# A change to a kernel

A Trainium2 kernel in raw Bass. Each change is traced through the code before it is run; then its result is given, and at the end why.

## The inputs

The reference program's inputs, by name, type and shape:

~~~text
L0_attn_x: float32 [4, 1024, 512]
L0_attn_qkv_w: float32 [1536, 512]
L0_attn_qkv_norm_w: float32 [512]
L0_attn_proj_w: float32 [512, 512]
L0_attn_proj_norm_w: float32 [512]
L0_attn_norm_w: float32 [512]
L0_attn_s: float32 [16]
L0_ffn_w_gate: float32 [2048, 512]
L0_ffn_w_up: float32 [2048, 512]
L0_ffn_w_down: float32 [512, 2048]
~~~

## The kernel

This version passes the check below. Parts that the changes do not touch are left out, as marked.

~~~python
import numpy as np
import concourse.bass as bass
from concourse import mybir
F32, F16, U32, I32 = mybir.dt.float32, mybir.dt.float16, mybir.dt.uint32, mybir.dt.int32
ALU = mybir.AluOpType
ACT = mybir.ActivationFunctionType
AX = mybir.AxisListType
P = 128
D = 512
KT = D // P
HEADS, HD = 16, 32
HPG = P // HD
GROUPS = HEADS // HPG
BATCH, SEQ = 4, 1024
TOK = BATCH * SEQ
BLK = 512
TPB = BLK // P
BPB = SEQ // BLK
NBLK = TOK // BLK
HALF = 2 * P
HID = 2048
HT = HID // P
NQ = 4
HPQ = HT // NQ
STEPS = 2 * GROUPS
SMALL = 280
LN_EPS, RMS_EPS, OUT_EPS = 1e-5, float(np.finfo(np.float32).eps), 1e-6
MAGIC = 1.5 * 2.0 ** 23
LEAST = 1e-12
X_SCALE = 2.0 ** 10
H_SCALE = 2.0 ** 9
QKV_SCALE = 2.0 ** -4
SCORE_SCALE = 2.0 ** -20
QL_SCALE = 2.0 ** -24
OUT_UNIT = 2.0 ** 32
class Count:
    def __init__(self, nc, name, per, before=0):
        self.sem, self.per, self.before = nc.alloc_semaphore(name), per, before
    def at(self, blk, k):
        if isinstance(blk, int):
            return self.before + self.per * blk + k
        return blk * self.per + (self.before + k)
# ... lines 43 to 46 left out
        after, last = s == GROUPS, s + 1 == STEPS
# ... lines 48 to 61 left out
DVE_KINDS = ("Q", "K", "V", "KT", "KV", "SC", "O", "ZT", "PJ", "D", "TX", "TH", "NA", "NR", "ST", "XN", "U", "WA", "WT", "RD",
             "HX", "FT", "QN", "SS", "SO", "HD", "WN")
def halves_late(seq):
    out, kept = [], []
    def needs(it, low):
        if it[0] == "U" or low[0] == "SL" and it[0] == "SC" or low == ("SL", *it[1:]):
            return True
        return low[0] == "UL" and it[0] == "D" and low[1] < HPQ * (it[1] + 1)
# ... lines 70 to 78 left out
TILES = [[(kind, h) for h in range(HPQ * q, HPQ * (q + 1)) for kind in ("G", "U")] for q in range(NQ)]
DOWN = [[("D", q, c) for c in range(TPB)] for q in range(NQ)]
def mix(q):
    return [x for n in range(TPB) for x in (*TILES[q][2 * n:2 * n + 2], DOWN[q - 1][n])]
def schedule():
    last = STEPS - 1
    return halves_late(attention(iter(TILES[0] + mix(1) + mix(2) + TILES[3] + DOWN[2] + DOWN[3]),
                                 lambda s: (1, 1, 1, 1, int(s < last)), 2))
def first_schedule():
    quarters = lambda kind, n: [(kind, n, i) for i in range(4)]
    hidden = lambda n: [(kind, n, i) for i in range(4) for kind in ("WH", "WC")]
    at = {
        ("G", 0): [("EL", 0), ("S4", 0), *quarters("WA", 0), ("N4", 0), ("SA", 0), ("WT", 0), ("FX", 0), ("FX", 1),
                   *quarters("WA", 1), ("FX", 2), ("FX", 3), ("EM", 0), ("MS", 0), ("WT", 1), *hidden(0), ("WL", 2),
                   *hidden(1), ("WL", 3), ("SA", 1)],
        ("U", 0): [("QN", 0)],
        ("G", 1): [("SA", 2)],
        ("U", 1): [("SA", 3), *quarters("WA", 2), ("SS", 0)],
        ("G", 2): [("WT", 2), ("SO", 0), *quarters("WA", 3)],
        ("U", 2): [*hidden(2), ("RD", 0), ("WL", 4)],
        ("G", 3): [("WT", 3), ("UM", 0), ("RD", 1)],
        ("U", 3): [*hidden(3), ("UM", 1), ("WL", 5), ("RD", 2)],
        ("G", 4): [("HX", 0), ("HX", 1), ("RD", 3)],
        ("U", 4): [("HX", 2), ("HX", 3), ("UM", 2), *quarters("WA", 4)],
        ("G", 5): [("FT", 0), ("FT", 1), ("SA", 4)],
        ("U", 5): [("FT", 2), ("FT", 3), ("UM", 3), ("TB", 0)],
        ("G", 6): [("WT", 4), *hidden(4), ("WL", 6)],
        ("U", 6): [("SO", 1), ("RD", 4), ("HD", 0), ("WN", 0)],
        ("G", 7): [*quarters("WA", 5)],
        ("U", 7): [("UM", 4)],
    }
    rest = ("-", 0)
    later = []
    for n in range(5, len(PIECES)):
        later += [*quarters("WA", n) * (n > 5), rest, rest, ("WT", n), rest, *hidden(n), ("WL", n + 2)]
    later = iter([x for x in later if x[1] < len(PIECES)])
    fill = iter(TILES[0] + TILES[1] + DOWN[0] + TILES[2] + DOWN[1] + TILES[3] + DOWN[2] + DOWN[3])
    seq = [next(fill) for _ in range(16)]
    out = [x for it in seq for x in at.pop(it, []) + [it]]
    for it in attention(fill, lambda s: (0, 1, 1, int(s == STEPS - 1), 1), 0):
        out.append(it)
        for unit in later:
            out.append(unit)
            if unit[0] not in ("WH", "WL"):
                break
    out = halves_late([it for it in out if it != rest])
    assert not at, at
    for q in range(NQ):
        for kind, it in (("gate", ("G", HPQ * q)), ("up", ("U", HPQ * q)), ("down", ("D", q, 0))):
            assert out.index(("WC", PIECES.index((kind, q)), 3)) < out.index(it), (kind, q)
    return out
PIECES = [("gate", 0), ("up", 0), ("gate", 1), ("up", 1), ("down", 0), ("gate", 2), ("up", 2), ("down", 1),
          ("gate", 3), ("up", 3), ("down", 2), ("down", 3)]
SEQUENCE = schedule()
SEQUENCE_0 = first_schedule()
POOL_TERNARY = 2
DVE_PIECES = 2
FIRST_HEADS = 3
FIRST = {"TX": "FX", "TH": "FT"}
N_SHARED = 4
def y_adds(blk):
    return [it for it in (SEQUENCE_0 if isinstance(blk, int) else SEQUENCE) if it[0] in ("D", "PJ")]
def pooled(blk):
    kinds = ("V", "Q", "K", "KT", "KV", "ZT", "PJ", "TX", "TH", "D", "FX", "FT", "WT", "SO")
    return [it for it in (SEQUENCE_0 if isinstance(blk, int) else SEQUENCE) if it[0] in kinds]
assert len(pooled(None)) % N_SHARED == 0
assert pooled(0)[-N_SHARED:] == pooled(None)[-N_SHARED:] and y_adds(0)[-N_SHARED:] == y_adds(None)[-N_SHARED:]
def build(nc, x, qkv_t, proj_t, gate_t, up_t, down_t, qn_w, on_w, pn_w, s_row, s_part, out):
    def sb(name, shape, dt):
        return nc.alloc_sbuf_tensor(name, shape, dt)
# ... lines 149 to 167 left out
    k_parts = sb("k_parts", [P, 2, HALF], F16)
    q_stack, k_stack = (sb(n, [3 * HD, HPG, HALF], F16) for n in ("q_stack", "k_stack"))
    ql = sb("ql", [P, 2, HALF], F32)
    kl = sb("kl", [P, HALF], F32)
# ... lines 172 to 186 left out
    mask = sb("mask", [P, HEADS, P], F32)
    lam_q = sb("lam_q", [P, GROUPS, P], F32)
    lam_k = sb("lam_k", [P, GROUPS, P], F32)
# ... lines 190 to 195 left out
    def table(*shape):
        start = used[0]
        used[0] += int(np.prod(shape))
        assert used[0] <= SMALL
        flat = small[:, start:used[0]]
        return flat if len(shape) == 1 else flat.rearrange("p (a b) -> p a b", a=shape[0])
# ... lines 202 to 223 left out
    banks = [nc.alloc_psum_tensor(f"bank{n}", [P, 512], F32) for n in range(8)]
    b_gate, b_up, b_sc, b_o = banks[0], banks[1], banks[2], banks[3]
    shared = banks[4:8]
    def bank_of(it, blk):
        order = pooled(blk)
        key = (FIRST[it[0]], it[1]) if ahead(blk) and it[0] in FIRST else it
        return shared[(order.index(key) - len(order)) % N_SHARED]
    def ahead(blk):
        return isinstance(blk, int) and blk < 0
    C = lambda name, per, before=0: Count(nc, name, per, before)
# ... lines 234 to 244 left out
    po = {k: C("pool_" + k, n, b) for k, n, b in (("RS", 2, 0), ("R", 2, 0))}
    ld_x = [C(f"ld_x{n}", 32) for n in range(2)]
    ld_y, st_y = C("ld_y", 16), C("st_y", 64, 16)
    stacked = {k: C("stacked_" + k, 3 * 16 * STEPS) for k in ("Q", "K")}
    def sem(name):
        return nc.alloc_semaphore(name)
    ld_qn, ld_on, ld_first = sem("ld_qn"), sem("ld_on"), [sem(f"ld_first{c}") for c in range(TPB)]
    ld_tab, ld_proj = sem("ld_tab"), sem("ld_proj")
    ld_qkv = [sem(f"ld_qkv{n}") for n in range(KT)]
    ld_piece = [sem(f"ld_piece{n}") for n in range(2)]
    s_ident, s_pool, s_arg, s_exp, s_mask, s_tab = (sem(n) for n in (
        "ident", "pool_chain", "exponents", "exp", "masked", "tables"))
    s_pro, s_sum, s_tern, s_red, s_scale, s_whi, s_ones, s_abs, s_clip = (sem(n) for n in (
        "pro_chain", "beta_sum", "ternary", "piece_max", "piece_scale", "piece_hi",
        "beta_total", "beta_part", "clipped"))
    s_inverse, s_clip_pool, s_total = sem("beta_inverse"), sem("clipped_pool"), sem("beta_read")
    s_spread, s_allmax = sem("piece_max_spread"), sem("piece_max_read")
    s_var0, s_rs0 = sem("first_variance"), sem("first_scale")
    s_wlo = {"dve": sem("piece_lo_dve"), "pool": sem("piece_lo_pool")}
    dram = {"gate": gate_t, "up": up_t, "down": down_t}
    def slot(n):
        return stage[:, n % 2, :, :]
    def piece_parts(n, i):
        kind, q = PIECES[n]
        if kind == "down":
            return [w[:, HPQ * q + i, :] for w in wd]
        h = HPQ * q + i
        return [w[:, :, P * h:P * (h + 1)] for w in (wg if kind == "gate" else wu)]
    def piece_raw(n, i):
        return slot(n)[:, i, :] if PIECES[n][0] == "down" else slot(n)[:, :, P * i:P * (i + 1)]
    def cut(n, quarters=4):
        if n < DVE_PIECES:
            return s_wlo["dve"], 4 * n + quarters
        return s_wlo["pool"], 4 * (n - DVE_PIECES) + quarters
    def raw(c):
        if c < KT:
            w = wd[1 - c // 2][:, :, :].rearrange("p i n -> p (i n)").bitcast(F32)
            return w[:, 3 * D * (c % 2):3 * D * (c % 2 + 1)], wq[:, c, :]
        return arena[:, 6144:8192], wp[:, :, :].rearrange("p k n -> p (k n)")
    def x_tile(blk, c):
        return x_late[:, c % 2, :] if ahead(blk) and c >= 2 else xin[:, c % 2, :]
    def shared_free(it, blk):
# ... lines 287 to 293 left out
        kind, k = other[0], other[1] + 1
        if kind == "WT":
            return s_allmax, k
        if kind == "SO":
            return s_total, k
        if kind in ("FX", "FT"):
            cnt = ve["TX" if kind == "FX" else "TH"]
            return cnt.sem, cnt.at(-1, k)
        if kind in ("D", "PJ"):
# ... lines 303 to 305 left out
        return cnt.sem, cnt.at(blk, k - (cnt.per if wrapped else 0))
    def tensor_item(e, it, blk):
        kind = it[0]
        if kind in ("V", "Q", "K", "KT", "KV", "ZT", "PJ", "TX", "TH", "D"):
            free = shared_free(it, blk)
            if free:
                e.wait_ge(*free)
            bank = bank_of(it, blk)
        def products(dst, lhs, rhs, start=True, stop=True):
            for n, (a, b) in enumerate(zip(lhs, rhs)):
                last = e.matmul(dst, a, b, start=start and n == 0, stop=stop and n == len(lhs) - 1)
            return last
        if kind == "V":
            c = it[1]
            if c == 0 and isinstance(blk, int):
                e.wait_ge(s_tern, KT)
            e.wait_ge(ve["TH"].sem, ve["TH"].at(blk, c + 1 - 4))
            t = slice(P * c, P * (c + 1))
            products(bank[:, :], [ht[n][:, k, t] for k in range(KT) for n in range(2)],
                     [wq[:, k, 2 * D:3 * D] for k in range(KT) for n in range(2)]).then_inc(pe["V"].sem, 1)
        elif kind in ("Q", "K"):
            s = it[1]
            a, j = divmod(s, GROUPS)
            if (kind, s) == ("Q", 0) and isinstance(blk, int):
                e.wait_ge(s_tern, KT)
            e.wait_ge(ve["TH"].sem, ve["TH"].at(blk, 2 * a + 2 - 4))
            f = (D if kind == "K" else 0) + P * j
            products(bank[:, 0:HALF], [wq[:, k, f:f + P] for k in range(KT) for n in range(2)],
                     [ht[n][:, k, HALF * a:HALF * (a + 1)] for k in range(KT) for n in range(2)])\
                .then_inc(pe[kind].sem, 1)
        elif kind == "KT":
            s = it[1]
            e.wait_ge(ve["K"].sem, ve["K"].at(blk, s + 1))
            for c in range(2):
                last = e.transpose(bank[:, P * c:P * (c + 1)], kl[:, P * c:P * (c + 1)], ident[:, :])
            last.then_inc(pe["KT"].sem, 1)
        elif kind == "SC":
            _, s, c = it
            e.wait_ge(ve["K"].sem, ve["K"].at(blk, s + 1))
            e.wait_ge(stacked["Q"].sem, stacked["Q"].at(blk, 48 * (s + 1)))
# ... lines 346 to 354 left out
            e.wait_ge(ve["KT"].sem, ve["KT"].at(blk, s + 1))
# ... lines 356 to 361 left out
        elif kind == "O":
# ... lines 363 to 372 left out
            for h in range(HPG):
                f = slice(P * j + HD * h, P * j + HD * (h + 1))
                last = products(b_o[:, P * c + HD * h:P * c + HD * (h + 1)],
                                [smp[0][:, h, :], smp[0][:, h, :], smp[1][:, h, :]],
                                [v[n][:, c, f] for n in (0, 1, 0)], start=False, stop=h == HPG - 1)
            last.then_inc(pe["O"].sem, 1)
        elif kind == "ZT":
            c = it[1]
            e.wait_ge(ve["ZN"].sem, ve["ZN"].at(blk, c + 1))
            for k in range(KT):
                last = e.transpose(bank[:, P * k:P * (k + 1)], o[:, c % 2, P * k:P * (k + 1)], ident[:, :])
            last.then_inc(pe["ZT"].sem, 1)
        elif kind == "PJ":
            c = it[1]
            if c == 0 and isinstance(blk, int):
                e.wait_ge(s_tern, KT + 1)
            e.wait_ge(ve["Z"].sem, ve["Z"].at(blk, c + 1))
            products(bank[:, :], [z[n][:, k, :] for k in range(KT) for n in range(2)],
                     [wp[:, k, :] for k in range(KT) for n in range(2)]).then_inc(pe["PJ"].sem, 1)
        elif kind in ("TX", "TH"):
            c = it[1]
            made = ve["XN" if kind == "TX" else "H"]
            e.wait_ge(made.sem, made.at(blk, c + 1))
            for k in range(KT):
                last = e.transpose(bank[:, P * k:P * (k + 1)], x_tile(blk, c)[:, P * k:P * (k + 1)], ident[:, :])
            last.then_inc(pe[kind].sem, 1)
        elif kind in ("G", "U"):
            h = it[1]
            if (kind, h) == ("G", 0):
                e.wait_ge(ve["TX"].sem, ve["TX"].at(blk, 0))
            if isinstance(blk, int):
                e.wait_ge(*cut(PIECES.index(("gate" if kind == "G" else "up", h // HPQ)), h % HPQ + 1))
            t = slice(P * h, P * (h + 1))
            w, bank, free = (wg, b_gate, ac["SILU"]) if kind == "G" else (wu, b_up, ve["GT"])
# ... lines 407 to 409 left out
        elif kind == "D":
            _, q, c = it
            e.wait_ge(ve["GL"].sem, ve["GL"].at(blk, HPQ * (q + 1)))
            if c == 0 and isinstance(blk, int):
                e.wait_ge(*cut(PIECES.index(("down", q))))
            g, t = gated[q % 2], slice(P * c, P * (c + 1))
            products(bank[:, :], [g[n][:, i, t] for i in range(HPQ) for n in (0, 0, 1)],
                     [wd[n][:, HPQ * q + i, :] for i in range(HPQ) for n in (0, 1, 0)]).then_inc(pe["D"].sem, 1)
    def scalar_item(e, it, blk):
        kind = it[0]
        if kind == "V":
            e.wait_ge(pe["V"].sem, pe["V"].at(blk, it[1] + 1))
            e.activation(v[0][:, it[1] % 2, :], bank_of(it, blk)[:, :], ACT.Copy, scale=QKV_SCALE).then_inc(ac["V"].sem, 1)
        elif kind in ("Q", "K"):
            parts = q_parts if kind == "Q" else k_parts
            e.wait_ge(pe[kind].sem, pe[kind].at(blk, it[1] + 1))
            if it[1] or not isinstance(blk, int):
                e.wait_ge(stacked[kind].sem, stacked[kind].at(blk, 48 * it[1]))
            e.activation(parts[:, 0, :], bank_of(it, blk)[:, 0:HALF], ACT.Copy, scale=QKV_SCALE).then_inc(ac[kind].sem, 1)
        elif kind == "KT":
            e.wait_ge(pe["KT"].sem, pe["KT"].at(blk, it[1] + 1))
            e.activation(kt[0], bank_of(it, blk)[:, 0:HALF], ACT.Copy).then_inc(ac["KT"].sem, 1)
        elif kind == "SC":
            _, s, c = it
            e.wait_ge(ve["SM"].sem, ve["SM"].at(blk, 2 * s + c + 1))
            e.activation(smp[0][:, :, :], sm[:, :, :], ACT.Copy).then_inc(ac["SM"].sem, 1)
        elif kind == "NA":
            c = it[1]
# ... lines 438 to 441 left out
        elif kind == "ZT":
            c = it[1]
            e.wait_ge(pe["ZT"].sem, pe["ZT"].at(blk, c + 1))
            e.activation(z[0][:, :, :], bank_of(it, blk)[:, :].rearrange("p (k t) -> p k t", k=KT), ACT.Copy)\
                .then_inc(ac["Z"].sem, 1)
        elif kind in ("TX", "TH"):
            c = it[1]
            dst, scale = (xt, X_SCALE) if kind == "TX" else (ht, 1.0)
            e.wait_ge(pe[kind].sem, pe[kind].at(blk, c + 1))
            e.activation(dst[0][:, :, P * c:P * (c + 1)], bank_of(it, blk)[:, :].rearrange("p (k t) -> p k t", k=KT),
                         ACT.Copy, scale=scale).then_inc(ac[kind].sem, 1)
        elif kind == "G":
            h = it[1]
            q = h // HPQ
            e.wait_ge(pe["G"].sem, pe["G"].at(blk, h + 1))
            e.wait_ge(ve["GL"].sem, ve["GL"].at(blk, h))
            e.activation(sg[:, :], b_gate[:, :], ACT.Silu, scale=sgate[:, q:q + 1]).then_inc(ac["SILU"].sem, 1)
        elif kind == "U":
            h = it[1]
            q = h // HPQ
            e.wait_ge(ve["GT"].sem, ve["GT"].at(blk, h + 1))
            e.activation(gated[q % 2][0][:, h % HPQ, :], sg[:, :], ACT.Copy).then_inc(ac["GH"].sem, 1)
    chain = [0]
    def vector_item(e, it, blk):
        kind = it[0]
        def lo(dst, src, scale, hi, ready, k):
            e.wait_ge(ready.sem, ready.at(blk, k))
            if scale == 1.0:
                return e.tensor_tensor(dst, src, hi, ALU.subtract)
            return e.scalar_tensor_tensor(out=dst, in0=src, scalar=scale, in1=hi, op0=ALU.mult, op1=ALU.subtract)
        def link(ins):
            chain[0] += 1
            ins.then_inc(ve["CHAIN"].sem, 1)
            e.wait_ge(ve["CHAIN"].sem, ve["CHAIN"].at(blk, chain[0]))
        if kind == "V":
            c = it[1] % 2
            lo(v[1][:, c, :], bank_of(it, blk)[:, :], QKV_SCALE, v[0][:, c, :], ac["V"], it[1] + 1).then_inc(ve["V"].sem, 1)
        elif kind == "Q":
            s = it[1]
            b = bank_of(it, blk)
            lo(q_parts[:, 1, :], b[:, 0:HALF], QKV_SCALE, q_parts[:, 0, :], ac["Q"], s + 1)\
                .then_inc(ve["QL"].sem, 1)
            e.tensor_tensor(ql[:, s % 2, :].rearrange("p (c t) -> p c t", c=2),
                            b[:, 0:HALF].rearrange("p (c t) -> p c t", c=2),
                            lam_q[:, s % GROUPS, :].unsqueeze(1).to_broadcast([P, 2, P]), ALU.mult)\
                .then_inc(ve["Q"].sem, 1)
        elif kind == "K":
            s = it[1]
            b = bank_of(it, blk)
            lo(k_parts[:, 1, :], b[:, 0:HALF], QKV_SCALE, k_parts[:, 0, :], ac["K"], s + 1)\
                .then_inc(ve["KL"].sem, 1)
            e.tensor_tensor(kl[:, :].rearrange("p (c t) -> p c t", c=2),
                            b[:, 0:HALF].rearrange("p (c t) -> p c t", c=2),
                            lam_k[:, s % GROUPS, :].unsqueeze(1).to_broadcast([P, 2, P]), ALU.mult)\
                .then_inc(ve["K"].sem, 1)
        elif kind == "KT":
            s = it[1]
            lo(kt[1], bank_of(it, blk)[:, 0:HALF], 1.0, kt[0], ac["KT"], s + 1).then_inc(ve["KT"].sem, 1)
        elif kind == "SC":
# ... lines 501 to 503 left out
            e.tensor_tensor(sm[:, :, :], b_sc[:, :].rearrange("p (h t) -> p h t", h=HPG),
                            mask[:, HPG * j:HPG * (j + 1), :], ALU.mult).then_inc(ve["SM"].sem, 1)
        elif kind == "SL":
            _, s, c = it
# ... lines 508 to 515 left out
                                   op0=ALU.mult, op1=ALU.mult).then_inc(ve["KVM"].sem, 1)
            e.wait_ge(ve["KVM"].sem, ve["KVM"].at(blk, s + 1))
            e.scalar_tensor_tensor(out=state1[:, :], in0=state[:, a, j, :], scalar=part[:, 4, j:j + 1],
                                   in1=kvm[:, 0, :], op0=ALU.mult, op1=ALU.add).then_inc(ve["S1"].sem, 1)
            e.wait_ge(ve["S1"].sem, ve["S1"].at(blk, s + 1))
            e.scalar_tensor_tensor(out=state[:, 1 - a, j, :], in0=state1[:, :], scalar=part[:, 4, j:j + 1],
                                   in1=kvm[:, 1, :], op0=ALU.mult, op1=ALU.add).then_inc(ve["S2"].sem, 1)
        elif kind == "O":
            _, s, c = it
            if c == 0:
                return
            a, j = divmod(s, GROUPS)
            e.wait_ge(pe["O"].sem, pe["O"].at(blk, 2 * s + 2))
            e.wait_ge(pe["ZT"].sem, pe["ZT"].at(blk, 2 * a))
            if s == 0 and isinstance(blk, int):
                e.wait_ge(s_tern, KT + 1)
            e.tensor_tensor(o[:, :, P * j:P * (j + 1)].rearrange("p c (h d) -> p c h d", h=HPG),
                            b_o[:, 0:HALF].rearrange("p (c h d) -> p c h d", c=2, h=HPG),
                            head[:, 3, HPG * j:HPG * (j + 1)].unsqueeze(1).unsqueeze(3).to_broadcast([P, 2, HPG, HD]),
                            ALU.mult).then_inc(ve["OUT"].sem, 1)
        elif kind == "NA":
            c = it[1]
            e.wait_ge(ac["SQ"].sem, ac["SQ"].at(blk, c + 1))
            e.tensor_tensor_reduce(out=osq[:, :], in0=osq[:, :], in1=on2_b[:, :], scale=1.0, scalar=0.0,
                                   op0=ALU.mult, op1=ALU.add, accum_out=nrm[:, 1, c % 2:c % 2 + 1])\
                .then_inc(ve["SUM"].sem, 1)
        elif kind == "NR":
            a = it[1]
            e.wait_ge(ve["SUM"].sem, ve["SUM"].at(blk, 2 * a + 2))
            link(e.tensor_scalar(nrm[:, 2, :], nrm[:, 0, :], RMS_EPS / D, RMS_EPS * OUT_EPS, ALU.mult, ALU.add))
            e.scalar_tensor_tensor(out=nrm[:, 3, :], in0=nrm[:, 1, :], scalar=1.0 / D, in1=nrm[:, 2, :],
                                   op0=ALU.mult, op1=ALU.add).then_inc(ve["U"].sem, 1)
# ... lines 548 to 555 left out
        elif kind in ("PJ", "D"):
# ... lines 557 to 579 left out
        elif kind == "XN":
            p = it[1]
            e.wait_ge(po["RS"].sem, po["RS"].at(blk, p + 1))
            for c in range(2):
                t = x_tile(blk, 2 * p + c)
                e.tensor_scalar(t, t, mv[:, c, 0:1], rs[:, 0, c:c + 1],
                                ALU.subtract, ALU.mult).then_inc(ve["XN"].sem, 1)
        elif kind == "TX":
            c = it[1]
# ... lines 589 to 602 left out
            e.wait_ge(pe["U"].sem, pe["U"].at(blk, h + 1))
# ... lines 604 to 611 left out
    def pool_item(e, it, blk):
        if it[0] == "ST":
            e.wait_ge(ve["VAR"].sem, ve["VAR"].at(blk, it[1] + 1))
            e.tensor_tensor(rs[:, :, :], var_ab[:, 0:2, :], mhalf[:, :].rearrange("p (a b) -> p a b", a=2), ALU.pow)\
                .then_inc(po["RS"].sem, 1)
        elif it[0] == "NR":
            e.wait_ge(ve["U"].sem, ve["U"].at(blk, it[1] + 1))
            e.tensor_tensor(nrm[:, 4, :], nrm[:, 3, :], mhalf[:, 0:2], ALU.pow).then_inc(po["R"].sem, 1)
    def rows(start, n):
        return slice(start, start + n) if isinstance(start, int) else bass.ds(start, n)
    def stack_item(e, it, blk):
        kind, s = it
        parts, stack, hi_at, lo_at = ((q_parts, q_stack, (0, 2), 1) if kind == "Q" else (k_parts, k_stack, (0, 1), 2))
        e.wait_ge(ac[kind].sem, ac[kind].at(blk, s + 1))
        for g in hi_at:
            e.dma_start(stack[HD * g:HD * (g + 1), :, :], parts[:, 0, :]).then_inc(stacked[kind].sem, 16)
        e.wait_ge(ve[kind + "L"].sem, ve[kind + "L"].at(blk, s + 1))
        e.dma_start(stack[HD * lo_at:HD * (lo_at + 1), :, :], parts[:, 1, :]).then_inc(stacked[kind].sem, 16)
    def load_x(e, blk, row, c):
        if ahead(blk):
            e.dma_start(x_tile(blk, c), x[rows(row + P * c, P), :]).then_inc(ld_first[c], 16)
            return
        e.wait_ge(pe["TH"].sem, pe["TH"].at(blk, c - 1))
        e.dma_start(xin[:, c % 2, :], x[rows(row + P * c, P), :]).then_inc(ld_x[c % 2].sem, 16)
    def blocks(e, body):
        body(0)
        with e.Fori(1, NBLK) as blk:
            body(blk)
    with nc.Block() as block:
        @block.sync
        def _(e):
# ... lines 643 to 645 left out
            def load_piece(n):
                kind, q = PIECES[n]
                if n >= 2:
                    e.wait_ge(*cut(n - 2))
                e.dma_start(slot(n), dram[kind][q, :, :, :]).then_inc(ld_piece[n % 2], 16)
            load_piece(0)
            for c in range(KT):
                e.dma_start(raw(c)[0], qkv_t[:, 1536 * c:1536 * (c + 1)]).then_inc(ld_qkv[c], 16)
                if c == 0:
                    load_piece(1)
            e.dma_start(qn_b[:, :], qn_w.partition_broadcast(P)).then_inc(ld_qn, 16)
            e.dma_start(raw(KT)[0], proj_t).then_inc(ld_proj, 16)
            e.dma_start(on2_b[:, :], on_w.partition_broadcast(P)).then_inc(ld_on, 16)
            e.dma_start(op_b[:, :], pn_w.partition_broadcast(P)).then_inc(ld_on, 16)
            def body(blk):
                row = (blk + 1) % NBLK * BLK
                adds = y_adds(blk)
                for it in SEQUENCE_0 if isinstance(blk, int) else SEQUENCE:
# ... lines 664 to 674 left out
                    elif it in adds and all(i[-1] != it[-1] for i in adds[adds.index(it) + 1:]):
                        c = it[-1]
                        e.wait_ge(ve["Y"].sem, ve["Y"].at(blk, adds.index(it) + 1))
                        e.dma_start(out[rows(blk * BLK + P * c, P), :], y[:, c, :]).then_inc(st_y.sem, 16)
                    elif kind == "WL":
                        load_piece(n)
            blocks(e, body)
            e.wait_ge(st_y.sem, st_y.at(NBLK, 0))
        @block.gpsimd
        def _(e):
            done = [0]
            def link(ins):
                done[0] += 1
                ins.then_inc(s_pool, 1)
                e.wait_ge(s_pool, done[0])
# ... lines 690 to 696 left out
            link(e.iota(sm[:, 1, :].bitcast(I32), [[1, P]], base=0, channel_multiplier=0))
            link(e.tensor_scalar(ramp_diff, sm[:, 0, :].bitcast(I32), 0.0, None, ALU.max))
            e.tensor_scalar(ramp_back, sm[:, 1, :].bitcast(I32), -1.0, float(P), ALU.mult, ALU.add)
            e.tensor_copy(ramp, sm[:, 1, :].bitcast(I32))
            e.wait_ge(ld_tab, 32)
            e.tensor_scalar(head[:, 0, :], sr[:, :], -1.0, None, ALU.mult)
            e.tensor_scalar(part[:, 0, :], sp[:, :], -1.0, None, ALU.mult)
            e.tensor_scalar(head[:, 1, :], sr[:, :], 0.0, float(P - 1), ALU.min, ALU.mult)
            e.tensor_scalar(part[:, 1, :], sp[:, :], 0.0, float(P - 1), ALU.min, ALU.mult)
            e.tensor_scalar(part[:, 2, :], sp[:, :], 0.0, float(P), ALU.min, ALU.mult).then_inc(s_arg, 1)
            e.wait_ge(s_arg, 1)
            def mask_exponent(h):
                return e.tensor_scalar(mask[:, h, :], ramp_diff, head[:, 0, h:h + 1], head[:, 1, h:h + 1],
                                       ALU.mult, ALU.add)
            for h in range(FIRST_HEADS):
                mask_exponent(h)
            def first_item(it):
                kind, n = it[:2]
                if kind == "S4":
                    e.wait_ge(s_var0, 1)
                    e.tensor_tensor(rs_0, var_0[:, 0:2, :], mhalf_0.rearrange("p (a c) -> p a c", a=2), ALU.pow)\
                        .then_inc(s_rs0, 1)
                    for h in range(FIRST_HEADS, HEADS):
                        last = mask_exponent(h)
                    last.then_inc(s_arg, 1)
                    e.memset(state[:, 0, :, :], 0.0)
                    for m in range(NBLK):
                        bound = 0.0 if m % BPB == 0 else float(np.finfo(np.float32).max)
                        e.memset(keep[:, 0, m:m + 1], -bound)
                        e.memset(keep[:, 1, m:m + 1], bound)
                elif kind == "RD" and n >= POOL_TERNARY:
                    w = raw(n)[0]
                    e.wait_ge(s_inverse, 1 if n < KT else 2)
                    link(e.tensor_scalar(w, w, beta[:, 4:5] if n < KT else beta[:, 5:6], MAGIC, ALU.mult, ALU.add))
                    e.tensor_scalar(w, w, MAGIC + 1.0, MAGIC - 1.0, ALU.min, ALU.max).then_inc(s_clip_pool, 1)
                elif kind == "MS":
                    e.wait_ge(s_exp, 2)
                    e.affine_select(out=mask[:, :, :], in_=mask[:, :, :], compare_op=ALU.is_ge, fill=0.0, base=0,
                                    pattern=[[0, HEADS], [1, P]], channel_multiplier=-1).then_inc(s_mask, 1)
                elif kind == "WC" and n >= DVE_PIECES:
                    i = it[2]
                    e.wait_ge(s_whi, 4 * n + i + 1)
                    hi_part, lo_part = piece_parts(n, i)
                    e.tensor_tensor(lo_part, piece_raw(n, i), hi_part, ALU.subtract).then_inc(cut(n)[0], 1)
            def body(blk):
                for it in SEQUENCE_0 if isinstance(blk, int) else SEQUENCE:
                    first_item(it)
                    pool_item(e, it, blk)
            blocks(e, body)
        @block.scalar
        def _(e):
            e.sem_inc(ac["SILU"].sem, ac["SILU"].before)
            for dst, src in ((sr[:, :], s_row.partition_broadcast(P)), (sp[:, :], s_part)):
                e.dma_start(dst, src).then_inc(ld_tab, 16)
            def first_item(it):
                kind, n = it[:2]
                if kind == "FX":
                    scalar_item(e, ("TX", n), -1)
                elif kind == "FT":
                    scalar_item(e, ("TH", n), -1)
                elif kind == "SA":
                    src, dst = raw(n)
                    e.wait_ge(ld_qkv[n] if n < KT else ld_proj, 16)
                    e.activation(dst, src, ACT.Abs, accum_out=beta[:, 12 + n:13 + n] if n < KT else beta[:, 1:2])\
                        .then_inc(s_abs, 1)
                elif kind == "UM":
                    src, dst = raw(n)
                    e.wait_ge(*((s_clip, n + 1) if n < POOL_TERNARY else (s_clip_pool, n + 1 - POOL_TERNARY)))
                    e.activation(dst, src, ACT.Copy, bias=-MAGIC).then_inc(s_tern, 1)
                elif kind == "EL":
                    e.wait_ge(s_arg, 1)
                    for j in range(GROUPS):
                        e.activation(lam_q[:, j, :], ramp, ACT.Exp, scale=part[:, 0, j:j + 1], bias=part[:, 1, j:j + 1])
                        e.activation(lam_k[:, j, :], ramp_back, ACT.Exp, scale=part[:, 0, j:j + 1],
                                     bias=part[:, 2, j:j + 1])
                    e.activation(head[:, 2, :], head[:, 1, :], ACT.Exp, scale=-1.0)
                    e.activation(part[:, 4, :], part[:, 0, :], ACT.Exp, scale=float(P))
                    e.activation(part[:, 5, :], part[:, 2, :], ACT.Exp, scale=-1.0).then_inc(s_exp, 1)
                elif kind == "EM":
                    e.wait_ge(s_arg, 2)
                    e.activation(mask[:, :, :], mask[:, :, :], ACT.Exp).then_inc(s_exp, 1)
                elif kind == "TB":
                    e.wait_ge(s_exp, 2)
                    e.activation(lam_q[:, :, :], lam_q[:, :, :], ACT.Copy, scale=QL_SCALE)
                    e.activation(lam_k[:, :, :], lam_k[:, :, :], ACT.Copy, scale=QKV_SCALE).then_inc(s_tab, 1)
                    e.wait_ge(s_mask, 1)
                    e.activation(mask[:, :, :], mask[:, :, :], ACT.Copy, scale=SCORE_SCALE).then_inc(s_tab, 1)
                elif kind == "WH":
                    i = it[2]
                    e.wait_ge(s_scale, n + 1)
                    last = e.activation(piece_parts(n, i)[0], piece_raw(n, i), ACT.Copy, scale=ws[:, n:n + 1])
                    if n >= DVE_PIECES:
                        last = e.activation(piece_raw(n, i), piece_raw(n, i), ACT.Copy, scale=ws[:, n:n + 1])
                    last.then_inc(s_whi, 1)
            def body(blk):
                for it in SEQUENCE_0 if isinstance(blk, int) else SEQUENCE:
                    first_item(it)
                    scalar_item(e, it, blk)
            blocks(e, body)
        @block.tensor
        def _(e):
            e.sem_inc(pe["ZT"].sem, pe["ZT"].before)
            e.wait_ge(s_ident, 2)
            def first_item(it):
                kind, n = it
                if kind == "FX":
                    tensor_item(e, ("TX", n), -1)
                elif kind == "FT":
                    tensor_item(e, ("TH", n), -1)
                elif kind in ("WT", "SO"):
                    free = shared_free(it, 0)
                    if free:
                        e.wait_ge(*free)
                    bank = bank_of(it, 0)
                    if kind == "WT":
                        e.wait_ge(s_red, n + 1)
                        e.transpose(bank[:, 0:P], pm[:, n:n + 1].to_broadcast([P, P]), ident[:, :]).then_inc(s_spread, 1)
# ... lines 814 to 817 left out
            def body(blk):
                for it in SEQUENCE_0 if isinstance(blk, int) else SEQUENCE:
                    if it[0] in ("FX", "FT", "WT", "SO"):
                        first_item(it)
                    else:
                        tensor_item(e, it, blk)
            blocks(e, body)
        @block.vector
        def _(e):
            done = [0]
            def link(ins):
                done[0] += 1
                ins.then_inc(s_pro, 1)
                e.wait_ge(s_pro, done[0])
# ... lines 832 to 834 left out
            e.tensor_copy(diag[:, :].rearrange("p (h d) -> p h d", h=HPG),
                          pm4[:, :].unsqueeze(2).to_broadcast([P, HPG, HD]))
            for name in ("Q", "K", "KT", "KVM", "SM", "OUT", "SUM", "Z", "Y", "GT", "GL"):
                e.sem_inc(ve[name].sem, ve[name].before)
            def power(a, b):
                link(e.tensor_scalar(am[:, a:b], am[:, a:b], LEAST, None, ALU.max))
                link(e.tensor_scalar(p2[:, a:b].bitcast(U32), am[:, a:b].bitcast(U32), 0x7F800000, None, ALU.bitwise_and))
                link(e.reciprocal(ip[:, a:b], p2[:, a:b]))
            def first_item(it):
# ... lines 844 to 856 left out
                elif kind == "N4":
                    e.wait_ge(s_rs0, 1)
                    for c in range(TPB):
                        t = x_tile(-1, c)
                        e.tensor_scalar(t, t, mv_0[:, c, 0:1], rs_0[:, 0, c:c + 1],
                                        ALU.subtract, ALU.mult).then_inc(ve["XN"].sem, 1)
                elif kind == "FX":
                    vector_item(e, ("TX", n), -1)
                elif kind == "FT":
                    vector_item(e, ("TH", n), -1)
                elif kind == "QN":
                    e.wait_ge(ld_qn, 16)
                    link(e.tensor_reduce(am[:, 12:13], qn_b[:, :], axis=AX.X, op=ALU.max, apply_absolute_value=True))
                    power(12, 13)
                    link(e.tensor_scalar(qn_b[:, :], qn_b[:, :], ip[:, 12:13], H_SCALE, ALU.mult, ALU.mult))
                elif kind == "HX":
                    e.wait_ge(pe["TX"].sem, pe["TX"].at(-1, n + 1))
                    t = x_tile(-1, n)
                    e.scalar_tensor_tensor(out=t, in0=t, scalar=rs_0[:, 1, n:n + 1], in1=qn_b[:, :],
                                           op0=ALU.mult, op1=ALU.mult).then_inc(ve["H"].sem, 1)
                elif kind == "SS":
                    e.wait_ge(s_abs, KT)
                    e.tensor_reduce(beta[:, 0:1], beta[:, 12:16], axis=AX.X, op=ALU.add).then_inc(s_sum, 1)
                elif kind == "SO":
                    e.wait_ge(s_ones, n + 1)
                    e.tensor_scalar(beta[:, 2 + n:3 + n], bank_of(it, 0)[:, 0:1], 1.0 / ((3 - 2 * n) * D * D), 1e-5,
                                    ALU.mult, ALU.max).then_inc(s_total, 1)
                    e.wait_ge(s_total, n + 1)
                    e.reciprocal(beta[:, 4 + n:5 + n], beta[:, 2 + n:3 + n]).then_inc(s_inverse, 1)
                elif kind == "RD" and n < POOL_TERNARY:
                    w = raw(n)[0]
                    e.wait_ge(s_inverse, 1)
                    link(e.tensor_scalar(w, w, beta[:, 4:5], MAGIC, ALU.mult, ALU.add))
                    e.tensor_scalar(w, w, MAGIC + 1.0, MAGIC - 1.0, ALU.min, ALU.max).then_inc(s_clip, 1)
                elif kind == "HD":
                    link(e.tensor_scalar(beta[:, 6:7], beta[:, 2:3], p2[:, 12:13], 1.0 / H_SCALE, ALU.mult, ALU.mult))
                    link(e.tensor_scalar(beta[:, 7:8], beta[:, 6:7], beta[:, 6:7], OUT_UNIT * HD ** -0.5,
                                         ALU.mult, ALU.mult))
                    e.wait_ge(s_exp, 2)
                    link(e.tensor_scalar(head[:, 3, :], head[:, 2, :], beta[:, 6:7], beta[:, 7:8], ALU.mult, ALU.mult))
                    e.wait_ge(s_tab, 2)
                elif kind == "WN":
                    e.wait_ge(ld_on, 32)
                    link(e.tensor_reduce(am[:, 13:14], op_b[:, :], axis=AX.X, op=ALU.max, apply_absolute_value=True))
                    power(13, 14)
                    link(e.tensor_tensor(op_b[:, :], op_b[:, :], on2_b[:, :], ALU.mult))
                    e.tensor_scalar(op_b[:, :], op_b[:, :], ip[:, 13:14], H_SCALE, ALU.mult, ALU.mult)
                    e.tensor_tensor(on2_b[:, :], on2_b[:, :], on2_b[:, :], ALU.mult)
                    link(e.tensor_scalar(beta[:, 8:9], beta[:, 3:4], p2[:, 13:14], 1.0 / H_SCALE, ALU.mult, ALU.mult))
                elif kind == "WA":
                    i = it[2]
                    e.wait_ge(ld_piece[n % 2], 16 * (n // 2 + 1))
                    if n and i == 0:
                        e.wait_ge(s_red, n)
                    last = e.tensor_reduce(pm4[:, i:i + 1], slot(n)[:, i, :], axis=AX.X, op=ALU.max,
                                           apply_absolute_value=True)
                    if i == 3:
                        link(last)
                        e.tensor_reduce(pm[:, n:n + 1], pm4[:, :], axis=AX.X, op=ALU.max).then_inc(s_red, 1)
                elif kind == "WT":
                    what, q = PIECES[n]
                    e.wait_ge(s_spread, n + 1)
                    e.tensor_reduce(am[:, n:n + 1], bank_of(it, 0)[:, 0:P], axis=AX.X, op=ALU.max).then_inc(s_allmax, 1)
                    e.wait_ge(s_allmax, n + 1)
                    power(n, n + 1)
                    if what == "gate":
                        e.tensor_scalar(sgate[:, q:q + 1], p2[:, n:n + 1], 2.0 ** -24, None, ALU.mult)
                        e.tensor_scalar(cu[:, q:q + 1], ip[:, n:n + 1], 2.0 ** -29, None, ALU.mult)
                    if what == "down":
                        g, u = PIECES.index(("gate", q)), PIECES.index(("up", q))
                        link(e.tensor_scalar(cd[:, q:q + 1], p2[:, g:g + 1], p2[:, u:u + 1], None, ALU.mult))
                        e.tensor_scalar(cd[:, q:q + 1], cd[:, q:q + 1], p2[:, n:n + 1], 2.0 ** -9, ALU.mult, ALU.mult)
                    e.tensor_scalar(ws[:, n:n + 1], ip[:, n:n + 1], 2.0 ** 14, None, ALU.mult).then_inc(s_scale, 1)
                elif kind == "WC" and n < DVE_PIECES:
# ... lines 931 to 933 left out
                    e.scalar_tensor_tensor(out=lo_part, in0=piece_raw(n, i), scalar=ws[:, n:n + 1], in1=hi_part,
                                           op0=ALU.mult, op1=ALU.subtract).then_inc(cut(n)[0], 1)
            def body(blk):
                chain[0] = 0
                if not isinstance(blk, int):
                    e.wait_ge(ve["S2"].sem, ve["S2"].at(blk, 0))
                    e.tensor_scalar(state[:, 0, :, :].rearrange("p j n -> p (j n)"),
                                    state[:, 0, :, :].rearrange("p j n -> p (j n)"),
                                    keep[:, 0, bass.ds(blk, 1)], keep[:, 1, bass.ds(blk, 1)], ALU.max, ALU.min)\
                        .then_inc(ve["KEEP"].sem, 1)
                    e.wait_ge(ve["KEEP"].sem, ve["KEEP"].at(blk, 0))
# ... lines 945 to 949 left out
def kernel(L0_attn_x, L0_attn_qkv_w, L0_attn_qkv_norm_w, L0_attn_proj_w, L0_attn_proj_norm_w,
# ... lines 951 to 953 left out
    def a(t):
        return np.asarray(t)
    by_dim = a(L0_attn_qkv_w).reshape(3, GROUPS, HPG, HD, D)
    qkv = np.concatenate([by_dim[:2].transpose(0, 1, 3, 2, 4).reshape(2 * D, D), by_dim[2].reshape(D, D)])
    hidden = lambda w: a(w).T.reshape(KT, P, NQ, HID // NQ).transpose(2, 1, 0, 3)
    arrays = {
# ... lines 960 to 967 left out
        "s_part": np.tile(a(L0_attn_s).reshape(GROUPS, HPG).T, (HD, 1)),
# ... lines 969 to 971 left out
    aps = [nc.dram_tensor(n, t.shape, mybir.dt.from_np(t.dtype), kind="ExternalInput").ap() for n, t in arrays.items()]
    out = nc.dram_tensor("out", (TOK, D), F32, kind="ExternalOutput").ap()
# ... lines 974 to 977 left out
~~~

## The check

Each version is built for the chip and then run in the instruction-level simulator with its race detector on. The run must end, and the outputs must be finite and agree with the reference within bounds. A version can fail by a data race, a semaphore race, a deadlock, NaN or inf, wrong values, a read of memory that it has not written, or a refusal by the build. The simulator fills memory that was never written with NaN and refuses most reads of bytes that still belong to an earlier tile.

## Change 1, to the kernel above

~~~diff
--- before.py
+++ after.py
@@ -99,13 +99,13 @@
         ("G", 3): [("WT", 3), ("UM", 0), ("RD", 1)],
         ("U", 3): [*hidden(3), ("UM", 1), ("WL", 5), ("RD", 2)],
         ("G", 4): [("HX", 0), ("HX", 1), ("RD", 3)],
-        ("U", 4): [("HX", 2), ("HX", 3), ("UM", 2), *quarters("WA", 4)],
+        ("U", 4): [("HX", 2), ("HX", 3), *quarters("WA", 4)],
         ("G", 5): [("FT", 0), ("FT", 1), ("SA", 4)],
-        ("U", 5): [("FT", 2), ("FT", 3), ("UM", 3), ("TB", 0)],
+        ("U", 5): [("FT", 2), ("FT", 3)],
         ("G", 6): [("WT", 4), *hidden(4), ("WL", 6)],
         ("U", 6): [("SO", 1), ("RD", 4), ("HD", 0), ("WN", 0)],
         ("G", 7): [*quarters("WA", 5)],
-        ("U", 7): [("UM", 4)],
+        ("U", 7): [],
     }
     rest = ("-", 0)
     later = []
@@ -257,7 +257,7 @@
     s_pro, s_sum, s_tern, s_red, s_scale, s_whi, s_ones, s_abs, s_clip = (sem(n) for n in (
         "pro_chain", "beta_sum", "ternary", "piece_max", "piece_scale", "piece_hi",
         "beta_total", "beta_part", "clipped"))
-    s_inverse, s_clip_pool, s_total = sem("beta_inverse"), sem("clipped_pool"), sem("beta_read")
+    s_inverse, s_tern_pool, s_total = sem("beta_inverse"), sem("ternary_pool"), sem("beta_read")
     s_spread, s_allmax = sem("piece_max_spread"), sem("piece_max_read")
     s_var0, s_rs0 = sem("first_variance"), sem("first_scale")
     s_wlo = {"dve": sem("piece_lo_dve"), "pool": sem("piece_lo_pool")}
@@ -318,7 +318,8 @@
         if kind == "V":
             c = it[1]
             if c == 0 and isinstance(blk, int):
-                e.wait_ge(s_tern, KT)
+                e.wait_ge(s_tern, POOL_TERNARY)
+                e.wait_ge(s_tern_pool, KT - POOL_TERNARY)
             e.wait_ge(ve["TH"].sem, ve["TH"].at(blk, c + 1 - 4))
             t = slice(P * c, P * (c + 1))
             products(bank[:, :], [ht[n][:, k, t] for k in range(KT) for n in range(2)],
@@ -327,7 +328,8 @@
             s = it[1]
             a, j = divmod(s, GROUPS)
             if (kind, s) == ("Q", 0) and isinstance(blk, int):
-                e.wait_ge(s_tern, KT)
+                e.wait_ge(s_tern, POOL_TERNARY)
+                e.wait_ge(s_tern_pool, KT - POOL_TERNARY)
             e.wait_ge(ve["TH"].sem, ve["TH"].at(blk, 2 * a + 2 - 4))
             f = (D if kind == "K" else 0) + P * j
             products(bank[:, 0:HALF], [wq[:, k, f:f + P] for k in range(KT) for n in range(2)],
@@ -385,7 +387,7 @@
         elif kind == "PJ":
             c = it[1]
             if c == 0 and isinstance(blk, int):
-                e.wait_ge(s_tern, KT + 1)
+                e.wait_ge(s_tern_pool, KT + 1 - POOL_TERNARY)
             e.wait_ge(ve["Z"].sem, ve["Z"].at(blk, c + 1))
             products(bank[:, :], [z[n][:, k, :] for k in range(KT) for n in range(2)],
                      [wp[:, k, :] for k in range(KT) for n in range(2)]).then_inc(pe["PJ"].sem, 1)
@@ -528,7 +530,7 @@
             e.wait_ge(pe["O"].sem, pe["O"].at(blk, 2 * s + 2))
             e.wait_ge(pe["ZT"].sem, pe["ZT"].at(blk, 2 * a))
             if s == 0 and isinstance(blk, int):
-                e.wait_ge(s_tern, KT + 1)
+                e.wait_ge(s_tern_pool, KT + 1 - POOL_TERNARY)
             e.tensor_tensor(o[:, :, P * j:P * (j + 1)].rearrange("p c (h d) -> p c h d", h=HPG),
                             b_o[:, 0:HALF].rearrange("p (c h d) -> p c h d", c=2, h=HPG),
                             head[:, 3, HPG * j:HPG * (j + 1)].unsqueeze(1).unsqueeze(3).to_broadcast([P, 2, HPG, HD]),
@@ -728,11 +730,16 @@
                     w = raw(n)[0]
                     e.wait_ge(s_inverse, 1 if n < KT else 2)
                     link(e.tensor_scalar(w, w, beta[:, 4:5] if n < KT else beta[:, 5:6], MAGIC, ALU.mult, ALU.add))
-                    e.tensor_scalar(w, w, MAGIC + 1.0, MAGIC - 1.0, ALU.min, ALU.max).then_inc(s_clip_pool, 1)
+                    link(e.tensor_scalar(w, w, MAGIC + 1.0, MAGIC - 1.0, ALU.min, ALU.max))
+                    e.tensor_scalar(raw(n)[1], w, MAGIC, 1.0, ALU.subtract, ALU.mult).then_inc(s_tern_pool, 1)
                 elif kind == "MS":
                     e.wait_ge(s_exp, 2)
                     e.affine_select(out=mask[:, :, :], in_=mask[:, :, :], compare_op=ALU.is_ge, fill=0.0, base=0,
                                     pattern=[[0, HEADS], [1, P]], channel_multiplier=-1).then_inc(s_mask, 1)
+                    e.tensor_scalar(lam_q[:, :, :], lam_q[:, :, :], QL_SCALE, 1.0, ALU.mult, ALU.mult)
+                    e.tensor_scalar(lam_k[:, :, :], lam_k[:, :, :], QKV_SCALE, 1.0, ALU.mult, ALU.mult)
+                    e.wait_ge(s_mask, 1)
+                    e.tensor_scalar(mask[:, :, :], mask[:, :, :], SCORE_SCALE, 1.0, ALU.mult, ALU.mult).then_inc(s_tab, 1)
                 elif kind == "WC" and n >= DVE_PIECES:
                     i = it[2]
                     e.wait_ge(s_whi, 4 * n + i + 1)
@@ -761,7 +768,7 @@
                         .then_inc(s_abs, 1)
                 elif kind == "UM":
                     src, dst = raw(n)
-                    e.wait_ge(*((s_clip, n + 1) if n < POOL_TERNARY else (s_clip_pool, n + 1 - POOL_TERNARY)))
+                    e.wait_ge(s_clip, n + 1)
                     e.activation(dst, src, ACT.Copy, bias=-MAGIC).then_inc(s_tern, 1)
                 elif kind == "EL":
                     e.wait_ge(s_arg, 1)
@@ -775,12 +782,6 @@
                 elif kind == "EM":
                     e.wait_ge(s_arg, 2)
                     e.activation(mask[:, :, :], mask[:, :, :], ACT.Exp).then_inc(s_exp, 1)
-                elif kind == "TB":
-                    e.wait_ge(s_exp, 2)
-                    e.activation(lam_q[:, :, :], lam_q[:, :, :], ACT.Copy, scale=QL_SCALE)
-                    e.activation(lam_k[:, :, :], lam_k[:, :, :], ACT.Copy, scale=QKV_SCALE).then_inc(s_tab, 1)
-                    e.wait_ge(s_mask, 1)
-                    e.activation(mask[:, :, :], mask[:, :, :], ACT.Copy, scale=SCORE_SCALE).then_inc(s_tab, 1)
                 elif kind == "WH":
                     i = it[2]
                     e.wait_ge(s_scale, n + 1)
@@ -894,7 +895,7 @@
                                          ALU.mult, ALU.mult))
                     e.wait_ge(s_exp, 2)
                     link(e.tensor_scalar(head[:, 3, :], head[:, 2, :], beta[:, 6:7], beta[:, 7:8], ALU.mult, ALU.mult))
-                    e.wait_ge(s_tab, 2)
+                    e.wait_ge(s_tab, 1)
                 elif kind == "WN":
                     e.wait_ge(ld_on, 32)
                     link(e.tensor_reduce(am[:, 13:14], op_b[:, :], axis=AX.X, op=ALU.max, apply_absolute_value=True))
~~~

### Trace

1. The diff, in its order.
   - `first_schedule`: ("UM", 2), ("UM", 3), ("UM", 4) and ("TB", 0) are removed from ("U", 4), ("U", 5), ("U", 7).
   - Semaphores: `s_clip_pool` becomes `s_tern_pool`.
   - Tensor V and Q: the wait `s_tern >= 4` becomes `s_tern >= 2` and `s_tern_pool >= 2`. PJ: `s_tern >= 5` becomes `s_tern_pool >= 3`.
   - Vector O at s == 0: the same replacement, `s_tern_pool >= 3`, before writing `o`.
   - gpsimd RD, n = 2, 3, 4: the clip is linked, then a third instruction writes `raw(n)[1]` (`wq[:, 2, :]`, `wq[:, 3, :]`, `wp`) and increments `s_tern_pool`.
   - gpsimd MS: scales `lam_q`, `lam_k` and `mask` in place, with one `s_tab` increment.
   - Scalar UM: waits only on `s_clip`, so only n = 0, 1 remain. Scalar TB is deleted.
   - Vector HD: waits `s_tab >= 1`.

2. Counts. UM runs for n = 0 (G3) and n = 1 (U3), so `s_tern` ends at 2. RD on gpsimd runs for n = 2 (U3), 3 (G4), 4 (U6), so `s_tern_pool` ends at 3. V and Q need 2 and 2, which cover pieces 0, 1 and 2, 3, since the three Pool increments come from one queue in order. PJ needs 3, which is n = 4. `s_tab` ends at 1. Every printed wait can be reached.

3. Arithmetic of the new ternary write. After the clip `w` lies in {MAGIC-1, MAGIC, MAGIC+1}; `(w - MAGIC) * 1.0` gives -1, 0 or 1 exactly in fp32, and the cast is exact. The old form added -MAGIC with the same result. The operands are SBUF, so the GpSimd ban on PSUM is not touched.

4. Could the new write to `wq[:, 2, :]` meet the scratch write by SA? `e.activation(dst, src, ACT.Abs, ...)` writes `raw(n)[1]` and increments `s_abs`. SS waits `s_abs >= KT`, then increments `s_sum`; SO on the vector increments `s_total` and then `s_inverse`, and RD waits `s_inverse >= 1`. The SO lines on the tensor engine (814 to 817) are left out, but the vector issues SS in U1 ahead of SO 0 in G2, and its own wait on `s_abs` comes first. So the scratch writes of n = 0..3 finish before RD 2. For n = 4, RD waits `s_inverse >= 2`; the wait that ties SO 1 to SA 4 is in the left-out lines and is unchanged.

5. Tables in MS. `e.wait_ge(s_exp, 2)` needs EL's last instruction and EM. EL's lam writes precede its increment on the scalar queue, which is strict FIFO. Pool then runs affine_select (increments `s_mask`), lam_q, lam_k, a wait `s_mask >= 1`, and the mask scaling with `s_tab`. Does `s_tab = 1` cover the two lam writes, which have no increment? Each Q7 core handles its own 16 partitions in order, and the Trainium skill (GPSIMD Engine Reference) says completion needs read and write done on all eight cores. The mask scaling cannot complete before each core has passed the lam work. The later mask read is on the same partitions and behind `s_mask`. HD then waits `s_tab >= 1` before vector Q, K and SC read these tables. Closed.

6. The removed UM 2 and UM 3 carried another role. `raw(2)[0]` is `wd[1 - 2 // 2]` = `wd[0]`, viewed as fp32 columns 0:1536, that is bytes 0 to 6143 per partition. `raw(3)[0]` is `wd[0]` bytes 6144 to 12287. PIECES[4] is ("down", 0), and `piece_parts(4, i)` returns `w[:, i, :]` of `wd`. If a row of `wd` is 512 halves (the `3 * D` fp32 split per chunk and the D product width `wd[n][:, HPQ*q+i, :]` against a 512-column bank agree), rows 0..3 of `wd[0]` are bytes 0 to 4095, inside `raw(2)[0]`. Who keeps the scalar write of those rows behind the last use of `raw(2)`?

7. Before the change: RD 2 on Pool incremented `s_clip_pool`; scalar UM 2 waited for it in U4, and WH(4, 0) followed in G6 on the same strict FIFO queue. That chain is gone. Now WH(4, 0) has `e.wait_ge(s_scale, n + 1)`, `s_scale >= 5`, then `e.activation(piece_parts(n, i)[0], ...)` writes `wd[0][:, 0, :]`.

8. Does `s_scale >= 5` reach back to RD 2? The fifth increment is vector WT 4, which waits `s_spread >= 5` (tensor WT 4) and `s_allmax`. Tensor WT 4 waits `s_red >= 5` and a free bank. In pooled order FT 0, FT 1, FT 2, FT 3 stand directly before WT 4, so its bank's earlier user is FT 0, released through `ve["TH"]`, a vector count. `s_red >= 5` comes from WA 4, which waits `ld_piece[0] >= 48`: loads of pieces 0, 2 and 4. WL 4 waits `cut(2)`, which is `s_wlo["pool"] >= 4`, from WC(2, 3).

9. Other waits on Pool that could carry the order. WL 5 and tensor U 4 to U 7 wait on WC 3, `s_wlo["pool"]` up to 8. In U3 the list is `*hidden(3), ("UM", 1), ("WL", 5), ("RD", 2)`, so WC(3, 3) is issued before RD 2 and its increment says nothing of RD 2. `s_rs0`, `s_mask` and `s_tab` are earlier, in G0. The next `s_wlo["pool"]` increment is WC(4, 0), which itself waits `s_whi >= 17`, raised by WH(4, 0). `po["RS"]` and `po["R"]` belong to ST and NR, not among the 16 leading G/U items. The `s_tern_pool` waits sit at V, Q, PJ and O, all after those 16 items.

10. Scalar's own waits from U3 to G6: WH on `s_scale` (vector WT), UM 1 on `s_clip` (vector RD 1), FT on `pe["TH"]`, SA 4 on `ld_proj`, G and U on tensor and vector counts. HX on the vector waits `pe["TX"]`. None names a Pool event after WC 3. Lines 407 to 409, 589 to 602 and 844 to 856 are left out; the only printed signals raised by RD 2 are `s_pool` (Pool's own link) and `s_tern_pool`. An edge would have to be in those unseen lines, and the unchanged ones could not have named the new semaphore.

11. So Pool's three passes over `raw(2)[0]` (two writes in place, one final read) and scalar's WH(4, 0..2), with WH(4, 3) inside the first 4096 bytes too, touch the same bytes on two engines with no ordering. Pool being ahead in wall time does not supply one.

12. Other places. `raw(0)` and `raw(1)` in `wd[1]`: UM 0 and 1 stay on scalar before WH 4, and Pool's WC 4 waits `s_whi`, so they hold. `raw(3)` meets PIECES[7], rows 4..7 of `wd[0]`, bytes 4096 to 8191, in the later list. Its ordering depends on WC(4, i) having followed RD 3 on Pool: WL 6 in G6 waits `cut(4)`, which comes after RD 3, and piece 6 then precedes piece 7's scale on the vector. That one closes. `o` at s == 0 waits `s_tern_pool >= 3`, which covers `raw(4)` in Pool.

13. Weighing. Counts, arithmetic and tables hold, and no cycle appears. The fault met first is the unordered pair RD 2 on Pool against WH(4, i) on scalar over `wd[0]`. In simulated time Pool would probably be done earlier, so values would likely be right; the race detector is expected to report it. The forecast is a data race, with some doubt left by the omitted lines.

Verdict before the run: it fails with a data race (chance of passing: 12 in 100).

### Result

The version failed with a data race.

~~~text
RaceCondition: Single-core race (core 0)
WRITE(wd_hi) without proper synchronization with prior op READ(wd_hi) which is Pool instruction #68, but this WRITE is only synchronized with Pool instructions through #63.
Prior Instruction I-470 :  PL TensorScalarPtr wait:S[pool_chain]>=4 out=[dt.float16@wq_set+3072:[[6144, 128], [1, 1536]]] in=[dt.float32@wd_hi_set:[[4096, 128], [1, 1536]], 12582912, 1] op0=AluOpType.subtract reverse0=False op1=AluOpType.mult reverse1=False apply_transpose=False is_tensor_scalar_addr=False is_scalar_tensor_tensor=False is_tensor_tensor_scan=False negate_second_output=False  update:S[ternary_pool]++1
Current Instruction I-696 : ACT Activation wait:S[piece_scale]>=5 out=[dt.float16@wd_hi_set:[[8192, 128], [1, 512]]] in=[dt.float32@stage_set:[[4096, 128], [1, 512]], 0, dt.float32@small_set+180:[[280, 128], [1, 1]], 0] func=ActivationFunctionType.Copy 
~~~

## Trying a fix

Steps 6 to 11 found this. Pool #68 (I-470) is RD 2's final read of wd_hi; I-696 is scalar WH(4, 0), synchronized only through Pool #63. The diff removed UM 2's wait. Scalar must wait for both Pool reads of wd[0], `s_tern_pool >= 2`, before piece 4.

~~~diff
--- before.py
+++ after.py
@@ -786,4 +786,6 @@
                     i = it[2]
                     e.wait_ge(s_scale, n + 1)
+                    if (n, i) == (PIECES.index(("down", 0)), 0):
+                        e.wait_ge(s_tern_pool, KT - POOL_TERNARY)
                     last = e.activation(piece_parts(n, i)[0], piece_raw(n, i), ACT.Copy, scale=ws[:, n:n + 1])
                     if n >= DVE_PIECES:
~~~

The count 2 is raised by RD 3, in G4, after RD 2 on the same queue, so it covers both reads of wd[0]; the scalar queue carries it to pieces 7 and 10. RD 2 and RD 3 need nothing that WH(4, 0) produces, so no cycle is added. The third increment follows the two counted ones on Pool. The remaining risk is a second race, likely around raw(4) in the arena, whose other users are partly left out. Chance of passing: 84 in 100.

The patched version passed the check.

The run confirms that the added wait orders the reported pair and shows no second fault; the patched version was not run on a chip. It adds more order than needed: "must wait for both Pool reads of wd[0]" overstates it, since piece 4's rows, bytes 0 to 4095, lie inside `raw(2)` and a count of 1 covers them. The scalar queue may thus wait for RD 3 too; the change itself stays whole.

## Why change 1 failed

The deciding rule is on the Trainium skill's architecture page: engines run in parallel and only semaphores order them. Before the change, scalar's UM 2 waited for Pool's clip through `s_clip_pool` and did the last read of the buffer itself; WH(4, 0) came behind that wait on the same strict FIFO queue, and behind that read through the vector's waits on scalar's later FT activations and `s_scale >= 5`.

A chip could be harmed too: an early WH would spoil Pool's source, or Pool's in-place writes would spoil `wd`.

The trace in hindsight. The trace reached the fault in steps 6 to 11. Its deciding counts recompute: `s_whi >= 17`, `cut(2)` is 4, `cut(3)` is 8, `ld_piece[0] >= 48`. Step 6 assumed `wd` rows of 512 halves; the message's partition pitch of 8192 halves over `HT` = 16 rows confirms it. Steps 4 and 10 leaned on left-out lines (814 to 817; 407 to 409, 589 to 602, 844 to 856), and the message settles step 10. Steps 5 and 12 closed the table scaling, `raw(3)` and `o`; the patched version keeps the table scaling and the `o` wait and drew no complaint, which is simulator evidence only. It does not test step 12's path for `raw(3)` alone, since the new wait now orders RD 3 before piece 7 as well.

To carry over. When a step that reads a reused scratch buffer moves to another engine, list every later write into those bytes, on any engine, and check that each is still ordered after the moved read, because the old queue order and the removed wait no longer supply it.
